# A change to a kernel

A Trainium2 kernel in Tile for eight cores. Each change is traced through the code before it is run; then its result is given, and at the end why.

## The inputs

From the reference program:

~~~python
kernel_name = 'mk_adaln_d1_jaxref_r8_b50e1b'
_drawn_inputs = setup_float32
def setup_float32(seed: int=0):
    np.random.seed(seed)
    _w = jnp.asarray
    def _L0_attn_setup():
        import jax, jax.numpy as jnp
        import numpy as np
        import math
        EPS_LN = 1e-05
        SCALE = 16.0
        def layer_norm(x, g):
            mean = jnp.mean(x, axis=-1, keepdims=True)
            var = jnp.var(x, axis=-1, keepdims=True)
            return (x - mean) * jax.lax.rsqrt(var + EPS_LN) * g
        def l2norm(t):
            n = jnp.linalg.norm(t, axis=-1, keepdims=True)
            return t / jnp.maximum(n, 1e-12)
        key = jax.random.key(0)
        ks = jax.random.split(key, 4)
        b, n, dim, h, dh = (4, 256, 128, 8, 64)
        inner = h * dh
        x = jax.random.normal(ks[0], (b, n, dim), dtype=jnp.float32)
        Wq = jax.random.normal(ks[1], (dim, inner), dtype=jnp.float32) * dim ** (-0.5)
        Wkv = jax.random.normal(ks[2], (dim, 2 * dh), dtype=jnp.float32) * dim ** (-0.5)
        Wout = jax.random.normal(ks[3], (inner, dim), dtype=jnp.float32) * inner ** (-0.5)
        norm_g = jnp.ones((dim,), dtype=jnp.float32)
        out_norm_g = jnp.ones((dim,), dtype=jnp.float32)
        return {'x': x, 'norm_g': norm_g, 'Wq': Wq, 'Wkv': Wkv, 'Wout': Wout, 'out_norm_g': out_norm_g}
    _L0_attn_in = _L0_attn_setup()
    def _L0_ffn_setup():
        import jax, jax.numpy as jnp
        import numpy as np
        B, T, D, E = (4, 128, 128, 8)
        HD = 4 * D
        key = jax.random.key(0)
        k1, k2, k3, k4 = jax.random.split(key, 4)
        std = 0.5 * D ** (-0.5)
        bound = 3.0 ** 0.5 * std
        x = jax.random.normal(k1, (B, T, D), dtype=jnp.float32)
        router_w = jax.random.normal(k2, (E, D), dtype=jnp.float32) * 0.02
        expert_fc = jax.random.uniform(k3, (E, D, HD), dtype=jnp.float32, minval=-bound, maxval=bound)
        expert_proj = jax.random.normal(k4, (E, D, HD), dtype=jnp.float32) * 0.02
        return {'x': x, 'router_w': router_w, 'expert_fc': expert_fc, 'expert_proj': expert_proj}
    _L0_ffn_in = _L0_ffn_setup()
    _L0_c = _w((lambda *s: np.random.randn(*s).astype(np.float32) * 0.05)(8, 128))
    _L0_wmod = _w((lambda *s: np.random.randn(*s).astype(np.float32) * 0.05)(128, 6 * 128) * 128 ** (-0.5))
    _d = {'L0_attn_x': _L0_attn_in['x'], 'L0_attn_norm_g': _L0_attn_in['norm_g'], 'L0_attn_Wq': _L0_attn_in['Wq'], 'L0_attn_Wkv': _L0_attn_in['Wkv'], 'L0_attn_Wout': _L0_attn_in['Wout'], 'L0_attn_out_norm_g': _L0_attn_in['out_norm_g'], 'L0_ffn_router_w': _L0_ffn_in['router_w'], 'L0_ffn_expert_fc': _L0_ffn_in['expert_fc'], 'L0_ffn_expert_proj': _L0_ffn_in['expert_proj'], 'L0_c': _L0_c, 'L0_wmod': _L0_wmod}
    _x0 = _d['L0_attn_x']
    _d['L0_attn_x'] = jax.random.normal(jax.random.fold_in(jax.random.key(0), 1), (8, 1024, 128), dtype=_x0.dtype)
    del _x0
    return _d
def setup_float32(seed=0):
    import zlib
    import numpy as np
    out = dict(_drawn_inputs(seed))
    spreads = {'L0_attn_norm_g': (1.0, 0.2), 'L0_attn_out_norm_g': (1.0, 0.2)}
    factors = {}
    for name, (base, spread) in spreads.items():
        noise = np.random.default_rng([zlib.crc32(name.encode()), seed]).standard_normal(out[name].shape)
        drawn = base * np.exp(spread * noise) if base else spread * noise
        out[name] = jnp.asarray(drawn.astype(out[name].dtype))
    for name, factor in factors.items():
        out[name] = (out[name] * factor).astype(out[name].dtype)
    return out
def setup_inputs():
    return {k: jnp.asarray(v).astype(jnp.bfloat16) for k, v in setup_float32(0).items()}
~~~

## The kernel

This version passes the check below. Parts that the changes do not touch are left out, as marked.

~~~python
import math
from collections import deque
from contextlib import ExitStack
import ml_dtypes
import numpy as np
from concourse import mybir
BF = mybir.dt.bfloat16
F32 = mybir.dt.float32
I16 = mybir.dt.int16
I32 = mybir.dt.int32
ACT = mybir.ActivationFunctionType
ALU = mybir.AluOpType
# ... lines 13 to 16 left out
NB = 4
CAP = 64
# ... lines 19 to 22 left out
def _consts():
    ident = np.eye(128, dtype=np.float32)
    upper = np.triu(np.ones((128, 128), np.float32))
    center = ident - 1.0 / 128.0
# ... lines 27 to 32 left out
    a = np.concatenate([ident, center, upper, sel, rev, part1, pad], axis=1)
    return a.astype(ml_dtypes.bfloat16)
class Handle:
    slot = None
# ... lines 37 to 51 stand in the diff
        self.ev[name] = Handle("dma", time)
    def place(self, task):
        op, prev = task[3], task[4]
        deps = ([prev] if prev is not None else []) if op.deps is None else op.deps
        deps = [self.ev.get(d) if isinstance(d, str) else d for d in deps]
        if None in deps:
            return None
        slot = 0.0
        if op.alloc:
            n, rel = self.pools[op.alloc]
            if len(rel) >= n:
                if rel[len(rel) - n] is None:
                    return None
# ... lines 65 to 70 stand in the diff
        return best
    def run(self):
        live = []
        while True:
            for task in self.tasks:
                task[3] = next(task[2], None)
                if task[3] is not None:
                    live.append(task)
            self.tasks = []
            if not live:
                return
            live.sort(key=lambda k: (k[0], k[1]))
# ... lines 83 to 96 stand in the diff
                rel.append(None)
            for f in op.free:
                p, i = (self.ev[f] if isinstance(f, str) else f).slot
                self.pools[p][1][i] = h.end
            if op.sig:
                self.ev[op.sig] = h
# ... lines 103 to 107 left out
def dv(n, ptr=0, mode=1):
    return 0.07 + n / (960.0 * mode) + 0.06 * ptr
def ac_(n, ap=0):
    return 0.07 + n / 1200.0 + 0.093 * ap
def pe(cols, mm=1, sw=0):
    return max(cols / 2000.0, 0.028 * mm) + 0.11 * sw
def po(n):
    return 0.1 + n * 0.002
def kernel(tc, ins, outs):
# ... lines 117 to 119 left out
    table = nc.inline_tensor(_consts(), name="ctab")
    itable = nc.inline_tensor(np.tile(np.arange(1, 513, dtype=np.int16), (128, 1)), name="itab")
    V, S, G, T = nc.vector, nc.scalar, nc.gpsimd, nc.tensor
# ... lines 123 to 133 stand in the diff
            return ps_m.tile(shape, dt, name="m", tag="m")
        ccol = const("ccol", [128, 1])
        nc.sync.dma_start(out=ccol[:], in_=c[:, :].rearrange("o d -> d o"))
# ... lines 137 to 141 left out
        cons = const("cons", [128, 396])
        nc.sync.dma_start(out=cons[:], in_=table[:, :])
        ident, center, upper = cons[:, 0:128], cons[:, 128:256], cons[:, 256:384]
        sel = cons[:, 384:386]
        rev = cons[:, 386:394]
        part1 = cons[:, 394:395]
        gcol = const("gcol", [128, 1])
        nc.sync.dma_start(out=gcol[:], in_=ins["L0_attn_norm_g"][:].rearrange("(d o) -> d o", o=1))
        w0 = const("w0", [128, 640])
# ... lines 151 to 158 left out
        wout = const("wout", [128, 4, 128])
# ... lines 160 to 173 left out
        es.enter_context(tc.manual_schedule(engines={ET.PE, ET.Activation, ET.DVE, ET.Pool}))
        S.preload_act_table_set("natural_log_exp_and_others")
        order.t["A"] = 1.5
# ... lines 177 to 180 left out
        ones = const("ones", [128, 128])
        G.memset(ones[:], 1.0)
        vA = const("vA", [128, 8, 65])
        G.memset(vA[:, :, 64:65], 1.0)
        def small(name, shape, dt=F32):
            return st.tile(shape, dt, name=name)
        def evac(dst, src, eng):
            if eng == "A":
# ... lines 189 to 199 stand in the diff
        dn = const("dn", [128, 8], F32)
        alph = const("alph", [128, 8], F32)
        rsall = const("rsall", [128, NB, 4, 4], F32)
        rkall = const("rkall", [128, 8])
        a2c, s2c = const("a2c", [128, 1], F32), const("s2c", [128, 1], F32)
        gag, gbf = const("gag", [128, 128]), const("gbf", [128, 128])
        woc = const("woc", [128, 4, 128])
        pjT = const("pjT", [128, 4, 8, 128])
        rT = const("rT", [128, 8])
        partf = const("partf", [128, 1], F32)
        def first_weights():
            cl = small("cl", [128, 1])
            yield Op("V", dv(1), ["ccol"])
# ... lines 213 to 215 left out
            S.activation(ce[:], cl[:], ACT.Exp, scale=-1.0)
            yield Op("V", 0.35, sig="chi")
# ... lines 218 to 220 left out
            V.tensor_tensor(chi[:], cr[:], ccol[:], ALU.mult)
            V.scalar_tensor_tensor(clo[:], cr[:], ccol[:], chi[:], ALU.mult, ALU.subtract)
            h = yield Op("P", 0.15, ["chi", "wm1"], alloc="m")
            mcol = mt([128, 2])
# ... lines 225 to 227 left out
                T.matmul(mcol[:, i : i + 1], w, clo[:], start=False, stop=True)
            yield Op("V", 0.35, [h, "cons", "wm1"], free=[h], sig="silu")
            acol = small("acol", [128, 1])
# ... lines 231 to 280 stand in the diff
            tp = mt([128, 2, 128], BF)
            for i in range(2):
                T.transpose(tp[:, i, :], z[:, i, :], ident)
            yield Op("V", dv(256), free=[h], sig=f"zT{g}")
            V.tensor_copy(zT[:, f0 : f0 + 2, :], tp[:])
        def keys(g):
# ... lines 287 to 299 stand in the diff
            yield Op("V", dv(256) + dv(128) + 2 * dv(2), sig=f"dn{g}")
            V.tensor_reduce(ss[:], sq[:, :, 0:128], AX.X, ALU.add)
            V.tensor_reduce(kn[:], sq[:, :, 128:192], AX.X, ALU.add)
# ... lines 303 to 314 stand in the diff
                kr[:].unsqueeze(2).unsqueeze(3).broadcast_to([128, 2, 2, 64]),
                ALU.mult,
            )
            h = yield Op("P", pe(256, 2), [e2], alloc="m")
            tk = mt([128, 2, 128], BF)
            for i in range(2):
                T.transpose(tk[:, i, :], kh[:, i, :, :].rearrange("p a d -> p (a d)"), ident)
            if lead:
                yield Op("A", ac_(256), [h], free=[h], sig=f"kT{g}")
            else:
                yield Op("V", dv(256), [h], free=[h], sig=f"kT{g}")
            evac(kT[:, fs, :], tk[:], "A" if lead else "V")
        def vals(g, kv, kv_h):
            fs = slice(2 * g, 2 * g + 2)
            yield Op("A", 0.2, [f"dn{g}"])
            S.activation(alph[:, fs], dn[:, fs], ACT.Ln)
            S.activation(alph[:, fs], alph[:, fs], ACT.Exp, scale=-0.5)
            yield Op("V", dv(128), free=[kv_h], sig=f"vA{g}")
            V.tensor_tensor(
                vA[:, fs, 0:64], kv[:, :, 192:256], alph[:, fs].unsqueeze(2).broadcast_to([128, 2, 64]), ALU.mult
            )
        def queries(b, pairs, lead):
            np_ = len(pairs)
            p0 = pairs[0]
# ... lines 339 to 349 stand in the diff
            sq = const(f"sq{b % 2}{p0}", [128, np_, 256])
            if lead:
# ... lines 352 to 358 stand in the diff
                e = yield Op("G", po(256 * np_), [f])
                G.tensor_tensor(sq[:], q_s[:], q_s[:], ALU.mult)
            h = yield Op("P", pe(0, 2 * np_), [e], alloc="m")
            n2 = mt([128, 2, 2 * np_])
            for i in range(np_):
                for t in range(2):
                    T.matmul(n2[:, t, 2 * i : 2 * i + 2], sq[:, i, 128 * t : 128 * t + 128], sel, start=True, stop=True)
            nq = small(f"nq{b}{p0}", [128, 2, 2 * np_])
            yield Op("V", dv(4 * np_), [h, f"dn{b}"], free=[h])
            V.scalar_tensor_tensor(
                nq[:],
                dn[:, f0 : f0 + 2].unsqueeze(2).broadcast_to([128, 2, 2 * np_]),
# ... lines 371 to 387 stand in the diff
                order.ev[f"qT{b}{p}"] = order.ev[f"qT{b}{p0}"]
            V.tensor_tensor(
# ... lines 390 to 396 stand in the diff
                T.matmul(mp[:, 128 * i : 128 * i + 128], clo[:].broadcast_to([128, 128]), wmod[:, o : o + 128], start=False, stop=True)
            for i, o in enumerate((384, 512)):
                T.matmul(mp[:, 256 + i : 257 + i], wmod[:, o : o + 128], chi[:], start=True, stop=False)
                T.matmul(mp[:, 256 + i : 257 + i], wmod[:, o : o + 128], clo[:], start=False, stop=True)
            sg = const("sg", [128, 256], F32)
            mg = const("mg", [128, 256], F32)
            yield Op("V", 0.8)
            V.tensor_scalar(a2c[:], mp[:, 257:258], 1.0, None, ALU.add)
            V.tensor_copy(s2c[:], mp[:, 256:257])
            V.tensor_scalar(sg[:], mp[:, 0:256], 0.0, 2.0, ALU.is_ge, ALU.mult)
            yield Op("V", dv(256), free=[h])
            V.scalar_tensor_tensor(mg[:], sg[:], -1.0, mp[:, 0:256], ALU.add, ALU.mult)
            yield Op("V", 2 * dv(128) + dv(256))
            V.tensor_scalar(mg[:], mg[:], 0.25, None, ALU.max)
            V.scalar_tensor_tensor(gbf[:], sg[:, 128:256], -1.0, mg[:, 128:256], ALU.add, ALU.mult)
            V.scalar_tensor_tensor(mg[:, 0:128], sg[:, 0:128], -1.0, mg[:, 0:128], ALU.add, ALU.mult)
            yield Op("V", dv(128), ["og"], sig="gates")
# ... lines 414 to 429 stand in the diff
            V.tensor_copy(rT[:], rp[:])
            for cc in range(4):
                h = yield Op("P", pe(512, 4), ["wpj"], alloc="m")
                pp = mt([128, 8, 128], BF)
                for e in range(4):
                    T.transpose(pp[:, e, :], wpj0[:, e, 128 * cc : 128 * cc + 128], ident)
                yield Op("P", pe(512, 4))
                for e in range(4, 8):
                    T.transpose(pp[:, e, :], wpj0[:, e, 128 * cc : 128 * cc + 128], ident)
                for q in range(2):
                    yield Op("V", dv(512), [h, "gates"], free=[h] if q else (), sig=f"pj{cc}")
                    V.tensor_tensor(
                        pjT[:, cc, 4 * q : 4 * q + 4, :], pp[:, 4 * q : 4 * q + 4, :],
                        gbf[:].unsqueeze(1).broadcast_to([128, 4, 128]), ALU.mult,
                    )
        units = [(b, p, j) for b in range(NB) for p in range(4) for j in range(4)]
        lead_units = [(0, p, j) for j in range(4) for p in (0, 1)]
        seq = lead_units + [u for u in units if u not in lead_units]
        s_t, pts, o_t = {}, {}, {}
        ons = [const(f"on{b}", [128, 2, 512]) for b in range(NB)]
# ... lines 450 to 456 stand in the diff
                        rows = slice(64 * a, 64 * a + 64)
                        T.matmul(
                            s[:, a, 256 * jj : 256 * jj + 256], kT[rows, 2 * j + jj, :],
                            qT[rows, p, 256 * b : 256 * b + 256], start=True, stop=True,
                        )
        def exps():
            for u in seq:
                yield Op("A", 0.91, [f"s{u}"], alloc="pt", free=[f"s{u}"], sig=f"e{u}")
                pt = pts[u] = ptp.tile([128, 2, 512], BF, name="pt")
                S.activation(pt[:], s_t.pop(u)[:], ACT.Exp, scale=16.0)
        def values():
# ... lines 468 to 474 stand in the diff
                o, pt = o_t[b, p], pts.pop(u)
                for jj in range(2):
                    for a in range(2):
                        for t in range(2):
                            k = 2 * a + t
                            i0 = 256 * jj + 128 * t
                            T.matmul(
                                o[:, k, :], pt[:, a, i0 : i0 + 128], vA[:, 2 * j + jj, :],
                                start=(j == 0 and jj == 0 and k == 0), stop=(j == 3 and jj == 1),
                                skip_group_check=True,
                            )
        def normed():
            for b in range(NB):
                for p in range(4):
                    yield Op("V", 0.5, [f"pv{(b, p, 3)}"], free=[f"pv{(b, p, 0)}"], sig=f"on{b}{p}")
# ... lines 490 to 501 left out
        def pick(tail, n, aps=0, vp=0, mode=1):
            v = ("V", dv(n, vp, mode))
            return [v, ("A", ac_(n, aps))] if tail else [v]
        def out_t(b):
            tail = b == NB - 1
            pool, key = (ps_s, "s") if tail else (ps_m, "m")
            for p in range(4):
                h = yield Op("P", pe(256, 2), [f"on{b}{p}", f"post{b - 2}"] if b > 1 else [f"on{b}{p}"], alloc="m")
                tp = mt([128, 2, 128], BF)
                for t in range(2):
                    T.transpose(tp[:, t, :], ons[b][:, t, 128 * p : 128 * p + 128], ident)
                h = yield Op(pick(tail and p == 3, 256), 0, free=[h], sig=f"oT{b}{p}")
                evac(oTs[b % 2][:, p, :, :], tp[:], h.eng)
# ... lines 515 to 543 left out
                (V if h.eng == "V" else G).tensor_tensor(dst, rl[:], rl[:], ALU.mult)
        def scatter_t(b, eb, csb, pmT):
            h = yield Op("P", pe(512, 4), [f"sl{b}"], alloc="m")
            sr = mt([128, 2, 128])
            for t in range(2):
                T.matmul(sr[:, t, :], csb[:, t : t + 1].broadcast_to([128, 128]), ident, start=True, stop=False)
                T.matmul(sr[:, t, :], eb[:, t : t + 1].broadcast_to([128, 128]), ident, start=False, stop=True)
            dr = const(f"dr{b % 2}", [128, 256], I16)
            yield Op("V", dv(256, 1), free=[h])
            V.tensor_scalar(dr[:], sr[:].rearrange("k t d -> k (t d)"), partf[:], None, ALU.subtract)
            yield Op("V", 4 * dv(256, 0, 4), sig=f"pmT{b}")
            for s in range(4):
                V.tensor_scalar(pmT[:, s, :], dr[:], 128.0 * s, None, ALU.is_equal)
        def flags():
            lim = small("lim", [128, 64])
            ok = small("ok", [128, 72], BF)
            rs = rsall[:].rearrange("k b p i -> k (b p i)")
            yield Op("V", 0.3, [f"on{NB - 1}3"])
# ... lines 562 to 568 stand in the diff
            bad = small("bad", [128, 72])
            yield Op("V", 0.3, free=[h], sig="flag")
# ... lines 571 to 574 left out
        def send(src, b):
            with tc.collective(replica_groups=[list(range(8))], shared_outs=[every[b][:]], sems=1) as cc:
                (recv,) = cc.sems
                cc.remote_dma_broadcast_einops(every[b][:], src, remote_sem=recv, repeat="R p f -> S p R f")
                cc.wait_inc(recv, 16, acquire=[every[b][:]])
            nc.sync.dma_start(
# ... lines 581 to 586 stand in the diff
            pool, key = (ps_s, "s") if tail else (ps_m, "m")
            oT = oTs[i2]
            def wt(name, shape, dt=BF):
                return const(f"{name}{i2}", shape, dt)
            def alloc(shape, dt=F32):
                return pool.tile(shape, dt, name=key, tag=key)
            deps = [f"oT{b}3", "woc"]
            if b > 1:
                deps.append(f"post{b - 2}")
            h = yield Op("P", pe(1024, 8), deps, alloc=key)
# ... lines 597 to 602 left out
            yield Op("V", 0.56)
            for t in range(2):
# ... lines 605 to 611 stand in the diff
            yield Op("V", 2 * dv(128, 1), deps=None if b else [h, "gates"], free=[h])
            for t in range(2):
                V.scalar_tensor_tensor(xg[:, t, :], op[:, t, :], r[:, t : t + 1], gag[:], ALU.mult, ALU.mult)
            yield Op("V", dv(256, 0, 2) + 0.56)
            V.tensor_tensor(x2[:], xg[:], x_sb[:, 2 * b : 2 * b + 2, :], ALU.add)
            mv2 = small(f"mv2{b}", [128, 2, 2])
            b62 = small(f"b62{b}", [128, 2, 6])
            for t in range(2):
# ... lines 620 to 626 stand in the diff
            for t in range(2):
                V.tensor_scalar(z2[:, t, :], x2[:, t, :], mv2[:, t, 0:1], r2[:, t : t + 1], ALU.subtract, ALU.mult)
            h = yield Op("P", pe(256, 2), alloc=key)
            hp = alloc([128, 2, 128], BF)
            for t in range(2):
                T.transpose(hp[:, t, :], z2[:, t, :], ident)
            h2T = wt("h2T", [128, 2, 128])
            h = yield Op(pick(tail, 256, 2, 2), 0, free=[h])
            if h.eng == "A":
                S.activation(h2T[:], hp[:], ACT.Identity, scale=a2c[:], bias=s2c[:])
            else:
                V.tensor_scalar(h2T[:], hp[:], a2c[:], s2c[:], ALU.mult, ALU.add)
            h = yield Op("P", 0.06, deps=None if b else [h, "rT"], alloc=key)
# ... lines 640 to 659 left out
            csb = rkall[:, 2 * b : 2 * b + 2]
            sl = small(f"sl{i2}", [128, 2])
            yield Op("V", 0.35, free=[h], sig=f"sl{b}")
            V.tensor_scalar(eb[:], m2[:], -float(CAP), 8.0 * CAP, ALU.mult, ALU.add)
            V.tensor_tensor(mc[:], cum[:], oh[:], ALU.mult)
# ... lines 665 to 668 left out
            order.add(prio_post + 0.5, scatter_t(b, eb, csb, pmT))
            if tail:
                order.add(prio_post + 0.6, flags())
            pm = wt("pm", [128, 2, 512])
# ... lines 673 to 714 stand in the diff
                for s in range(4):
                    T.matmul(fo[:, t, :], pmT[:, s, 128 * t : 128 * t + 128], ys[:, s, :], start=(s == 0), stop=(s == 3))
            y = ys_last if tail else wt("y", [128, 256])
            yield Op("V", dv(256), [h, "flag"] if tail else None, free=[h])
            V.tensor_tensor(
                y[:, 0:256], fo[:].rearrange("k t d -> k (t d)"), x2[:].rearrange("k t d -> k (t d)"), ALU.add
# ... lines 721 to 727 stand in the diff
        order.add(-1, queries(0, (0,), True))
        order.add(-0.5, queries(0, (1,), True))
        order.add(0, exps())
# ... lines 731 to 749 stand in the diff
        fi = const("fi", [1, 1], I32)
        V.tensor_scalar(fi[:], fl[:], 0.5, None, ALU.is_gt)
        flag = nc.values_load(fi[:], min_val=0, max_val=1)
        with tc.If(flag > 0):
            for b in range(NB):
                for t in range(2):
                    f = 2 * b + t
                    on = const("r_on", [128, 512])
                    for hd in range(8):
                        p, rows = hd // 2, slice(64 * (hd % 2), 64 * (hd % 2) + 64)
                        s = ps_s.tile([128, 2, 512], F32, name="s")
                        for i in range(2):
                            T.matmul(
                                s[:, i, :], qT[rows, p, 128 * f : 128 * f + 128],
                                kT[rows, 4 * i : 4 * i + 4, :].rearrange("d f t -> d (f t)"), start=True, stop=True,
# ... lines 765 to 767 left out
                        V.tensor_scalar(m[:], m[:], -16.0, None, ALU.mult)
                        pr = const("r_p", [128, 8, 128])
                        S.activation(
                            pr[:].rearrange("k f t -> k (f t)"), s[:].rearrange("k a t -> k (a t)"), ACT.Exp,
                            scale=16.0, bias=m[:],
# ... lines 773 to 804 left out
                    z2 = const("r_z2", [128, 128])
# ... lines 806 to 815 left out
                    V.tensor_tensor(eq[:], eq[:], rev, ALU.mult)
# ... lines 817 to 820 left out
                    for e in range(8):
                        hh = mt([128, 4, 128])
                        for cc in range(4):
                            T.matmul(hh[:, cc, :], wfc[:, e, 128 * cc : 128 * cc + 128], h2T[:], start=True, stop=True)
                        rl = const("r_rl", [128, 4, 128])
                        V.tensor_scalar(rl[:], hh[:], 0.0, None, ALU.max)
                        V.tensor_tensor(rl[:], rl[:], rl[:], ALU.mult)
                        yp = mt([128, 128])
                        for cc in range(4):
                            T.matmul(yp[:], rl[:, cc, :], pjT[:, cc, e, :], start=(cc == 0), stop=(cc == 3))
                        V.scalar_tensor_tensor(acc[:], yp[:], oh[:, e : e + 1], acc[:], ALU.mult, ALU.add)
                    y = const(f"r_y{b}", [128, 258 if b == NB - 1 else 256])
                    V.tensor_copy(y[:, 128 * t : 128 * t + 128], acc[:])
                if b == NB - 1:
                    V.memset(y[:, 256:258], 0.0)
                send(y[:], b)
~~~

## The check

Each version is built for the chip and then run in the instruction-level simulator with its race detector on. The run must end, and the outputs must be finite and agree with the reference within bounds. A version can fail by a data race, a semaphore race, a deadlock, NaN or inf, wrong values, a read of memory that it has not written, or a refusal by the build. The simulator fills memory that was never written with NaN and refuses most reads of bytes that still belong to an earlier tile. Tile gives a tile its slot at its first write; tiles of one tag take their slots in the order in which the code first writes them, while other ready work may be reordered; a deadlock over slots is found when the kernel is built.

## Change 1, to the kernel above

~~~diff
--- before.py
+++ after.py
@@ -37,15 +37,22 @@
     def __init__(self, eng, end):
         self.eng, self.end = eng, end
 class Op:
-    def __init__(self, eng, dur, deps=None, alloc=None, free=(), sig=None):
+    def __init__(self, eng, dur, deps=None, alloc=None, free=(), sig=None, mode="full"):
+        self.mode = mode
         self.alts = eng if isinstance(eng, list) else [(eng, dur)]
         self.deps, self.alloc, self.free, self.sig = deps, alloc, free, sig
+def rank(q):
+    prio, op = q[1][0], q[1][3]
+    if q[2] == "A" and q[3] < 0.6:
+        return min(prio, -0.2)
+    return min(prio, 1.5) if op.free else prio
 class Order:
     def __init__(self, pools):
         self.t = {"P": 0.0, "A": 0.0, "V": 0.0, "G": 0.0}
         self.pools = {k: (n, []) for k, n in pools.items()}
         self.ev = {}
         self.tasks = []
+        self.mode = "full"
     def add(self, prio, gen):
         self.tasks.append([prio, len(self.tasks), gen, None, None])
     def at(self, name, time):
@@ -65,6 +72,8 @@
                 slot = rel[len(rel) - n] + HOP
         best = None
         for eng, dur in op.alts:
+            if eng == "P" and op.mode != self.mode:
+                dur += 0.11
             s = max([slot, self.t[eng]] + [d.end + (0.0 if d.eng in (eng, "dma") else HOP) for d in deps])
             if best is None or s + dur < best[0] + best[3]:
                 best = (s, task, eng, dur)
@@ -83,14 +92,16 @@
             cands = [q for q in map(self.place, live) if q]
             assert cands, [(k[0], k[3].alts, k[3].deps, k[3].alloc) for k in live]
             best = min(cands, key=lambda q: q[0])
-            for q in cands:
-                if q[2] == best[2] and q[1][0] < best[1][0] and q[0] < best[0] + 0.6 * best[3]:
+            for q in sorted(cands, key=rank):
+                if q[2] == best[2] and rank(q) < rank(best) and q[0] < best[0] + min(0.25, 0.6 * best[3]):
                     best = q
                     break
             start, task, eng, dur = best
             op = task[3]
             h = Handle(eng, start + dur)
             self.t[eng] = h.end
+            if eng == "P":
+                self.mode = op.mode
             if op.alloc:
                 rel = self.pools[op.alloc][1]
                 h.slot = (op.alloc, len(rel))
@@ -123,11 +134,11 @@
     with ExitStack() as es:
         cp = es.enter_context(tc.sbuf_pool(name="const", bufs=1))
         st = es.enter_context(tc.sbuf_pool(name="stat", bufs=1))
-        ptp = es.enter_context(tc.sbuf_pool(name="pt", bufs=8))
+        ptp = es.enter_context(tc.sbuf_pool(name="pt", bufs=16))
         ps_s = es.enter_context(tc.psum_pool(name="ps_s", bufs=2))
         ps_o = es.enter_context(tc.psum_pool(name="ps_o", bufs=1))
         ps_m = es.enter_context(tc.psum_pool(name="ps_m", bufs=3))
-        order = Order({"s": 2, "o": 1, "m": 3, "pt": 8})
+        order = Order({"s": 2, "o": 1, "m": 3, "pt": 16})
         def const(name, shape, dt=BF):
             return cp.tile(shape, dt, name=name)
         def mt(shape, dt=F32):
@@ -189,11 +200,10 @@
                 S.activation(dst, src, ACT.Copy)
             else:
                 V.tensor_copy(dst, src)
+        scol, ucol = const("scol", [128, 1]), const("ucol", [128, 1])
         chi, clo = const("chi", [128, 1]), const("clo", [128, 1])
         acw = const("acw", [128, 768])
         bq = const("bq", [128, 4], F32)
-        brow = const("brow", [128, 256])
-        G.memset(brow[:], 0.0)
         zT = const("zT", [128, 8, 128])
         kT = const("kT", [128, 8, 128])
         qT = const("qT", [128, 4, 1024])
@@ -231,50 +241,50 @@
             V.tensor_scalar(acol[:], mcol[:, 1:2], 1.0, None, ALU.add)
             aC = const("aC", [128, 128])
             V.tensor_scalar(aC[:], center, acol[:], None, ALU.mult)
-            scol = const("scol", [128, 1])
             V.tensor_copy(scol[:], mcol[:, 0:1])
             h = yield Op("P", 0.2, alloc="m")
             K = mt([128, 132])
             T.matmul(K[:, 0:128], center, aC[:], start=True, stop=True)
             T.matmul(K[:, 128:129], center, scol[:], start=True, stop=True)
-            yield Op("V", 0.5, [h, "gcol"])
+            yield Op("V", 0.45, [h, "gcol"])
             gK = const("gK", [128, 128])
             V.tensor_scalar(gK[:], K[:, 0:128], gcol[:], None, ALU.mult)
-            ucol = const("ucol", [128, 1])
             V.tensor_scalar(ucol[:], K[:, 128:129], gcol[:], None, ALU.mult)
             e = yield Op("A", ac_(128), [h], free=[h])
             S.activation(acw[:, 512:640], K[:, 0:128], ACT.Copy)
-            h = yield Op("P", 0.9, ["wkv", "wq", e], alloc="s")
+            h2 = yield Op("P", 0.12, ["wkv", e], alloc="m")
+            wk_ = mt([128, 132])
+            T.matmul(wk_[:, 0:128], gK[:], w0[:, 512:640], start=True, stop=True)
+            h = yield Op("P", 0.6, ["wq"], alloc="s")
             wp = ps_s.tile([128, 2, 512], F32, name="s")
-            T.matmul(wp[:, 1, 0:128], gK[:], w0[:, 512:640], start=True, stop=True)
-            T.matmul(wp[:, 1, 128:256], scol[:].broadcast_to([128, 128]), center, start=True, stop=True)
-            T.matmul(wp[:, 1, 256:384], ucol[:].broadcast_to([128, 128]), w0[:, 512:640], start=True, stop=True)
+            for p in range(4):
+                T.matmul(wk_[:, 128 + p : 129 + p], w0[:, 128 * p : 128 * p + 128], ucol[:], start=True, stop=True)
             T.matmul(wp[:, 0, :], gK[:], w0[:, 0:512], start=True, stop=True)
-            for p in range(4):
-                T.matmul(wp[:, 1, 384 + p : 385 + p], w0[:, 128 * p : 128 * p + 128], ucol[:], start=True, stop=True)
-            yield Op("A", ac_(128), [h], sig="acw_kv")
-            S.activation(acw[:, 640:768], wp[:, 1, 0:128], ACT.Copy)
-            e = yield Op("V", dv(256), [h], sig="brow")
-            V.tensor_copy(brow[0:1, :], wp[0:1, 1, 128:384])
-            yield Op("V", dv(4), [h], sig="bq")
-            V.tensor_copy(bq[:], wp[:, 1, 384:388])
-            yield Op("A", ac_(512), [h], free=[h], sig="acw_q")
-            S.activation(acw[:, 0:512], wp[:, 0, :], ACT.Copy)
+            yield Op("A", ac_(128), [h2], sig="acw_kv")
+            S.activation(acw[:, 640:768], wk_[:, 0:128], ACT.Copy)
+            yield Op("V", dv(4), [h], free=[h2], sig="bq")
+            V.tensor_copy(bq[:], wk_[:, 128:132])
+            yield Op("V", dv(256), [h], sig="acw_q0")
+            V.tensor_copy(acw[:, 0:256], wp[:, 0, 0:256])
+            order.add(2, late_weights(h, wp))
+        def late_weights(h, wp):
+            yield Op("A", ac_(256), ["hksq0"], free=[h], sig="acw_q1")
+            S.activation(acw[:, 256:512], wp[:, 0, 256:512], ACT.Copy)
         def tokens(g):
             f0 = 2 * g
             mv = small(f"mv0_{g}", [128, 2, 2])
             b6 = small(f"b60_{g}", [128, 2, 6])
-            yield Op("V", 0.56, ["x0" if g == 0 else "x1"])
+            yield Op("V", 0.66, ["x0"] if g == 0 else ["x1", f"z{g - 1}"])
             for i in range(2):
                 V.bn_stats(b6[:, i, :], x_sb[:, f0 + i, :])
             for i in range(2):
                 V.bn_aggr(mv[:, i, :], b6[:, i, :])
             r = small(f"r0_{g}", [128, 2])
-            yield Op("A", 0.3)
+            yield Op("A", 0.43)
             S.activation(r[:], mv[:, :, 1], ACT.Ln, bias=epst[:])
             S.activation(r[:], r[:], ACT.Exp, scale=-0.5)
             z = const(f"z{g}", [128, 2, 128])
-            yield Op("V", 2 * dv(128, 2, 4))
+            yield Op("V", 2 * dv(128, 2, 4), sig=f"z{g}")
             for i in range(2):
                 V.tensor_scalar(z[:, i, :], x_sb[:, f0 + i, :], mv[:, i, 0:1], r[:, i : i + 1], ALU.subtract, ALU.mult)
             h = yield Op("P", pe(256, 2), alloc="m")
@@ -287,13 +297,15 @@
             f0 = 2 * g
             fs = slice(f0, f0 + 2)
             lead = g == 0
-            kv_h = yield Op("P", pe(1024, 4), ["acw_kv", "brow", f"zT{g}"], alloc="m")
-            kv = mt([128, 2, 256])
+            kv_h = yield Op("P", pe(1024, 4), ["acw_kv", f"zT{g}"], alloc="s" if lead else "m")
+            kv = ps_s.tile([128, 2, 256], F32, name="s") if lead else mt([128, 2, 256])
             for i in range(2):
-                T.matmul(kv[:, i, :], zT[:, f0 + i, :], acw[:, 512:768], start=True, stop=False)
-                T.matmul(kv[:, i, :], ones[:], brow[:], start=False, stop=True)
+                T.matmul(kv[:, i, 0:128], zT[:, f0 + i, :], acw[:, 512:640], start=True, stop=False)
+                T.matmul(kv[:, i, 0:128], scol[:].broadcast_to([128, 128]), center, start=False, stop=True)
+                T.matmul(kv[:, i, 128:256], zT[:, f0 + i, :], acw[:, 640:768], start=True, stop=False)
+                T.matmul(kv[:, i, 128:256], ucol[:].broadcast_to([128, 128]), w0[:, 512:640], start=False, stop=True)
             sq = const(f"hksq{g}", [128, 2, 192])
-            yield Op("A", ac_(384))
+            yield Op("A", ac_(384), sig=f"hksq{g}")
             S.activation(sq[:], kv[:, :, 0:192], ACT.Square)
             ss = small(f"ss{g}", [128, 2])
             kn = small(f"kn{g}", [128, 2])
@@ -303,12 +315,12 @@
             V.tensor_scalar(dn[:, fs], ss[:], 1.0 / 128.0, EPS, ALU.mult, ALU.add)
             V.scalar_tensor_tensor(kn[:], dn[:, fs], 1e-24, kn[:], ALU.mult, ALU.max)
             kr = small(f"kr{g}", [128, 2])
-            e = yield Op("A", 0.3)
+            e = yield Op("A", 0.43)
             S.activation(kr[:], kn[:], ACT.Ln, scale=2.0**20)
             S.activation(kr[:], kr[:], ACT.Exp, scale=-0.5, bias=k10[:])
             kh = const(f"kh{g}", [128, 2, 2, 64])
             e2 = yield Op("V", dv(256), [e], sig=f"kh{g}")
-            order.add(0.5 if lead else 3, vals(g, kv, kv_h))
+            order.add(2.6, vals(g, kv, kv_h))
             V.tensor_tensor(
                 kh[:],
                 kv[:, :, 128:192].unsqueeze(2).broadcast_to([128, 2, 2, 64]),
@@ -339,11 +351,12 @@
             f0 = 2 * b
             cols = slice(256 * b, 256 * b + 256)
             zt = zT[:, f0 : f0 + 2, :].rearrange("p f t -> p (f t)")
-            deps = ["acw_q", f"zT{b}"]
+            deps = [f"acw_q{p0 // 2}", f"zT{b}"]
             if b:
                 deps.append("qT02" if b == 1 else f"qT{b - 1}{p0}")
-            h = yield Op("P", pe(256 * np_, np_), deps, alloc="m")
-            qp = mt([128, np_, 256])
+            po_ = p0 == 0 and lead
+            h = yield Op("P", pe(256 * np_, np_), deps, alloc="o" if po_ else "m")
+            qp = ps_o.tile([128, np_, 256], F32, name="o") if po_ else mt([128, np_, 256])
             for i, p in enumerate(pairs):
                 T.matmul(qp[:, i, :], acw[:, 128 * p : 128 * p + 128], zt, start=True, stop=True)
             q_s = const(f"q_s{b % 2}{p0}", [128, np_, 256])
@@ -352,7 +365,7 @@
                 e = yield Op("A", np_ * ac_(256, 1), [h, "bq"])
                 for i, p in enumerate(pairs):
                     S.activation(sq[:, i, :], qp[:, i, :], ACT.Square, bias=bq[:, p : p + 1])
-            f = yield Op("V", np_ * dv(256, 1), [h, "bq"], free=[h])
+            f = yield Op("V", np_ * dv(256, 1), [h, e, "bq"] if lead else [h, "bq"], free=[h])
             for i, p in enumerate(pairs):
                 V.tensor_scalar(q_s[:, i, :], qp[:, i, :], bq[:, p : p + 1], None, ALU.add)
             if not lead:
@@ -371,17 +384,29 @@
                 1e-24 / 256.0, n2[:], ALU.mult, ALU.max,
             )
             rq = small(f"rq{b}{p0}", [128, 2, 2 * np_], BF)
-            yield Op("A", 0.3)
+            yield Op("A", 0.43)
             S.activation(nq[:], nq[:], ACT.Ln, scale=2.0**20)
             S.activation(rq[:], nq[:], ACT.Exp, scale=-0.5, bias=k10[:])
-            h = yield Op("P", pe(256 * np_, 4 * np_, 2), alloc="m")
+            if not lead:
+                rqx = const(f"rqx{b % 2}{p0}", [128, 4 * np_, 64])
+                yield Op("G", po(128 * np_))
+                G.tensor_copy(
+                    rqx[:], rq[:].rearrange("k t a -> k (t a)").unsqueeze(2).broadcast_to([128, 4 * np_, 64])
+                )
+            h = yield Op("P", pe(256 * np_, 2 * np_), alloc="m", mode="col" if lead else "full")
             rb = mt([128, np_, 2, 128])
             for i in range(np_):
                 for t in range(2):
-                    for a in range(2):
+                    if lead:
+                        for a in range(2):
+                            T.matmul(
+                                rb[64 * a : 64 * a + 64, i, t, :],
+                                rq[:, t, 2 * i + a : 2 * i + a + 1].broadcast_to([128, 64]), ident, start=True, stop=True,
+                            )
+                    else:
+                        k = 2 * np_ * t + 2 * i
                         T.matmul(
-                            rb[64 * a : 64 * a + 64, i, t, :], rq[:, t, 2 * i + a : 2 * i + a + 1].broadcast_to([128, 64]), ident,
-                            start=True, stop=True,
+                            rb[:, i, t, :], rqx[:, k : k + 2, :].rearrange("k a d -> k (a d)"), ident, start=True, stop=True
                         )
             yield Op("V", dv(256 * np_), free=[h], sig=f"qT{b}{p0}")
             for p in pairs:
@@ -390,7 +415,7 @@
                 qT[:, p0 : p0 + np_, cols], q_s[:], rb[:].rearrange("k p t d -> k p (t d)"), ALU.mult
             )
         def mod_rows():
-            h = yield Op("P", pe(512, 8), ["silu", "wm2"], alloc="m")
+            h = yield Op("P", pe(512, 8), ["silu", "wm2", "qT01"], alloc="m")
             mp = mt([128, 260])
             for i, o in enumerate((256, 640)):
                 T.matmul(mp[:, 128 * i : 128 * i + 128], chi[:].broadcast_to([128, 128]), wmod[:, o : o + 128], start=True, stop=False)
@@ -414,16 +439,16 @@
             V.tensor_tensor(gag[:], mg[:, 0:128], og[:], ALU.mult)
         def prep_out():
             ws = small("ws", [128, 4])
-            yield Op("V", dv(512), ["wout"])
+            yield Op("V", dv(512), ["wout", "qT01"])
             V.tensor_reduce(ws[:], wout[:], AX.X, ALU.add)
             yield Op("V", dv(4))
             V.tensor_scalar(ws[:], ws[:], 1.0 / 128.0, None, ALU.mult)
             yield Op("G", po(512), sig="woc")
             G.tensor_tensor(woc[:], wout[:], ws[:].unsqueeze(2).broadcast_to([128, 4, 128]), ALU.subtract)
         def prep_experts():
-            yield Op("V", dv(1), ["cons"])
+            yield Op("V", dv(1), ["qT01"])
             V.tensor_copy(partf[:], part1)
-            h = yield Op("P", 0.05, ["rw"], alloc="m")
+            h = yield Op("P", 0.05, alloc="m")
             rp = mt([128, 8], BF)
             T.transpose(rp[:], rw0[:], ident[0:8, 0:8])
             yield Op("V", dv(8), free=[h], sig="rT")
@@ -450,7 +475,7 @@
         def scores():
             for u in seq:
                 b, p, j = u
-                yield Op("P", pe(512, 4, 1), [f"kT{j}", f"qT{b}{p}"], alloc="s", sig=f"s{u}")
+                yield Op("P", pe(512, 4), [f"kT{j}", f"qT{b}{p}"], alloc="s", sig=f"s{u}", mode="row")
                 s = s_t[u] = ps_s.tile([128, 2, 512], F32, name="s")
                 for jj in range(2):
                     for a in range(2):
@@ -468,7 +493,7 @@
             for u in units:
                 b, p, j = u
                 yield Op(
-                    "P", pe(520, 8, 1), [f"e{u}", f"vA{j}"], alloc="o" if j == 0 else None, free=[f"e{u}"], sig=f"pv{u}"
+                    "P", pe(520, 8), [f"e{u}", f"vA{j}"], alloc="o" if j == 0 else None, free=[f"e{u}"], sig=f"pv{u}"
                 )
                 if j == 0:
                     o_t[b, p] = ps_o.tile([128, 4, 65], F32, name="o")
@@ -562,7 +587,7 @@
             V.tensor_scalar(lim[:], rs, 1e-30, None, ALU.is_ge)
             V.scalar_tensor_tensor(ok[:, 0:64], rs, 1e20, lim[:], ALU.is_le, ALU.mult)
             yield Op("V", 0.1, [f"sl{NB - 1}"])
-            V.tensor_scalar(ok[:, 64:72], rkall[:], float(CAP), None, ALU.is_le)
+            V.tensor_scalar(ok[:, 64:72], rkall[:], 0.5 * float(CAP), None, ALU.is_le)
             h = yield Op("P", 0.05, alloc="m")
             cnt = mt([128, 72])
             T.matmul(cnt[:], ones[:], ok[:], start=True, stop=True)
@@ -581,6 +606,11 @@
                 out=out[:, :, :].rearrange("r (p f) d -> p r f d", f=8)[:, :, 2 * b : 2 * b + 2, :],
                 in_=every[b][:, :, 0:256].rearrange("p r (f d) -> p r f d", f=2),
             )
+        def evac_y(b, base, n, yp, ys, h, y0, tail):
+            h = yield Op(pick(tail, 128 * n), 0, [h], free=[y0], sig=f"ys{b}{base // 2}")
+            if n == 4:
+                order.ev[f"ys{b}1"] = h
+            evac(ys[:, base : base + n, :], yp[:], h.eng)
         def post(b):
             tail = b == NB - 1
             i2 = b % 2
@@ -605,7 +635,7 @@
                 V.bn_stats(b6[:, t, :], op[:, t, :])
             for t in range(2):
                 V.bn_aggr(mv[:, t, :], b6[:, t, :])
-            yield Op("A", 0.3)
+            yield Op("A", 0.43)
             r = ln_scale(mv, f"r1{b}")
             xg = wt("xg", [128, 2, 128])
             x2 = wt("x2", [128, 2, 128])
@@ -620,7 +650,7 @@
                 V.bn_stats(b62[:, t, :], x2[:, t, :])
             for t in range(2):
                 V.bn_aggr(mv2[:, t, :], b62[:, t, :])
-            yield Op("A", 0.3)
+            yield Op("A", 0.43)
             r2 = ln_scale(mv2, f"r2{b}")
             z2 = wt("z2", [128, 2, 128])
             yield Op("V", 2 * dv(128, 2, 4))
@@ -673,42 +703,45 @@
             yield Op("V", 2 * dv(512, 1, 4))
             for t in range(2):
                 V.tensor_scalar(pm[:, t, :], iota[:], sl[:, t : t + 1], None, ALU.is_equal)
-            h = yield Op("P", pe(1024, 2), alloc=key)
-            xp = alloc([128, 512])
-            for t in range(2):
-                T.matmul(xp[:], z2[:, t, :], pm[:, t, :], start=(t == 0), stop=(t == 1))
             xs = wt("xs", [128, 512])
-            g0 = h
-            for q in range(2):
-                qs = slice(256 * q, 256 * q + 256)
-                h = yield Op(pick(tail, 256, 2, 2), 0, [g0], free=[g0] if q else (), sig=f"xs{b}{q}")
+            parts = []
+            for qs in (slice(0, 256), slice(256, 512)) if tail else (slice(0, 512),):
+                h = yield Op("P", pe(2 * (qs.stop - qs.start), 2), alloc=key)
+                xp = alloc([128, qs.stop - qs.start])
+                for t in range(2):
+                    T.matmul(xp[:], z2[:, t, :], pm[:, t, qs], start=(t == 0), stop=(t == 1))
+                parts.append((qs, h, xp))
+            for q, (qs, h, xp) in enumerate(parts):
+                h = yield Op(pick(tail, qs.stop - qs.start, 2, 2), 0, [h], free=[h], sig=f"xs{b}{q}")
+                if not tail:
+                    order.ev[f"xs{b}1"] = h
                 if h.eng == "A":
-                    S.activation(xs[:, qs], xp[:, qs], ACT.Identity, scale=a2c[:], bias=s2c[:])
+                    S.activation(xs[:, qs], xp[:], ACT.Identity, scale=a2c[:], bias=s2c[:])
                 else:
-                    V.tensor_scalar(xs[:, qs], xp[:, qs], a2c[:], s2c[:], ALU.mult, ALU.add)
+                    V.tensor_scalar(xs[:, qs], xp[:], a2c[:], s2c[:], ALU.mult, ALU.add)
             r2s = wt("r2s", [128, 8, 4, CAP])
             for s in range(4):
                 order.add(prio_post + 0.1 * s, ffn(b, s, xs, r2s, pool, key, tail))
             ys = wt("ys", [128, 4, 128])
-            okey, opool = ("o", ps_o) if tail else (key, pool)
-            first = True
             for s in range(4):
                 deps = [f"sq{b}{s}", "pj3"] if tail else [f"sq{b}{k}" for k in range(4)] + ["pj3"]
-                h = yield Op("P", pe(512, 8, 1), deps, alloc=okey if first else None)
-                if first:
-                    y0 = h
-                    yp = opool.tile([128, 4, 128], F32, name=okey, tag=okey)
-                    first = False
+                if s % 2 == 0 and (tail or s == 0):
+                    okey, opool = ("o", ps_o) if tail and s else ("m", ps_m)
+                    h = y0 = yield Op("P", pe(512, 8), deps, alloc=okey, mode="col")
+                    yp = opool.tile([128, 2 if tail else 4, 128], F32, name=okey, tag=okey)
+                    base = s
+                else:
+                    h = yield Op("P", pe(512, 8), deps, mode="col")
                 for cc in range(4):
                     for i in range(2):
                         e = 2 * s + i
                         T.matmul(
-                            yp[CAP * i : CAP * i + CAP, s, :], r2s[:, e, cc, :], pjT[:, cc, e, :],
+                            yp[CAP * i : CAP * i + CAP, s - base, :], r2s[:, e, cc, :], pjT[:, cc, e, :],
                             start=(cc == 0), stop=(cc == 3),
                         )
-            for q in range(2):
-                h2 = yield Op(pick(tail, 256), 0, [h], free=[y0] if q else (), sig=f"ys{b}{q}")
-                evac(ys[:, 2 * q : 2 * q + 2, :], yp[:, 2 * q : 2 * q + 2, :], h2.eng)
+                if s == 3 or (tail and s == 1):
+                    n = s + 1 - base
+                    order.add(prio_post, evac_y(b, base, n, yp, ys, h, y0, tail))
             h = yield Op("P", pe(1024, 8), [f"ys{b}0", f"ys{b}1", f"pmT{b}"], alloc=key)
             fo = alloc([128, 2, 128])
             for t in range(2):
@@ -721,7 +754,7 @@
             )
             yield Op("G", 0.6, sig=f"post{b}")
             send(y[:], b)
-        prio_post = 6
+        prio_post = 0.5
         order.add(-2, first_weights())
         order.add(-1, tokens(0))
         order.add(-1, keys(0))
@@ -731,19 +764,19 @@
         order.add(1, scores())
         order.add(2, normed())
         for g in range(1, 4):
-            order.add(-0.4 + 0.1 * g, tokens(g))
-            order.add(-0.4 + 0.1 * g, keys(g))
+            order.add(2.1 + 0.1 * g, tokens(g))
+            order.add(2.1 + 0.1 * g, keys(g))
         order.add(3, queries(0, (2, 3), False))
-        order.add(4, values())
+        order.add(2.05, values())
         for b in range(1, NB):
-            order.add(5, queries(b, (0, 1), False))
-            order.add(5, queries(b, (2, 3), False))
+            order.add(0.8, queries(b, (0, 1), False))
+            order.add(0.8, queries(b, (2, 3), False))
         for b in range(NB):
-            order.add(prio_post - 1 + b * 0.01, out_t(b))
+            order.add(prio_post + b * 0.01, out_t(b))
             order.add(prio_post + b * 0.01, post(b))
-        order.add(8, mod_rows())
-        order.add(8, prep_out())
-        order.add(8, prep_experts())
+        order.add(3, mod_rows())
+        order.add(3.1, prep_out())
+        order.add(3.2, prep_experts())
         order.run()
         fl = const("fl", [1, 1], F32)
         V.tensor_reduce(fl[:], every[NB - 1][0:1, :, 256], AX.X, ALU.max)
~~~

### Trace

1. Hunks in order.
 - `Op.mode`, `rank`, `Order.mode`: host-side scheduling only.
 - `pt` 8 to 16 in the pool and in `Order`.
 - `scol`, `ucol` hoisted; `brow` gone.
 - `first_weights`: new `wk_` (tag m), `wp` (tag s), `late_weights`; signals `acw_q0`, `acw_q1`.
 - `tokens`: chained by `z{g}`.
 - `keys`: lead `kv` moves to tag s; bias comes from two more accumulating matmuls.
 - `queries`: lead `qp` for p0=0 moves to tag o; new `rqx` on GpSimd.
 - `mod_rows`, `prep_out`, `prep_experts`: new dependencies.
 - `flags`: limit becomes `0.5 * float(CAP)`.
 - `post`: split `xp`, split `yp`, `evac_y`; priorities change.

2. Scheduler. `rank` reads `q[1][0]`, `q[1][3]`, `q[2]`, `q[3]`, matching the tuple `(s, task, eng, dur)`. Only the choice among placeable operations changes. Readiness is still `None in deps` and the unfreed-slot test, so no operation is emitted ahead of a named dependency.

3. Space. A `pt` tile is 2·512·2 = 2048 bytes per partition, so the growth is 16 KiB. The full SBUF sum cannot be formed from the printed lines. The large printed tiles (`pjT` 8 KiB, `qT` 8 KiB, `ons` 8 KiB, two `r2s` at 4 KiB each) stay far below the roughly 208 KiB the Trainium skill gives as usable. PSUM is 2·2 + 1 + 3 = 8 banks, unchanged.

4. `wk_`. Gram weights fill columns 0:128, then four one-column products fill 128:132. Each matmul is a complete start/stop group, so clearing the bank's bits harms no open sum. The Activation read of 0:128 and the Vector read of 128:132 are both emitted after all five matmuls. `free=[h2]` sits on the `bq` operation, placed after `acw_kv`, so both readers precede reuse. `ucol` is written in the Vector step before any use.

5. Are all of `acw`'s columns written before they are read? 0:256 by Vector under `acw_q0`, 256:512 by `late_weights` under `acw_q1`, 512:640 and 640:768 by Activation. Queries wait on `acw_q{p0 // 2}`: p0=0 gives 0, p0=1 gives 0 (columns 128:256), p0=2 gives 1 (256:512). Every reader lands inside its half.

6. Do the s slots deadlock? `wp` is index 0, since `acw_kv` follows its allocation; lead `kv` is index 1. The first score is index 2 and needs index 0 freed by `late_weights`, which needs only `hksq0`, that is, `kv` written and squared. The second score needs index 1, freed by `vals(0)`, which needs `dn0` and no slot. No cycle. `vals` is added only once `kh` is being emitted, so every `kv` reader precedes the release.

7. `kv` arithmetic. `kv[:, i, 0:128]` starts, accumulates `scol` against `center` and stops; then 128:256 starts. That start clears the bank's bits, as the PSUM page says, but columns 0:128 are already complete and their data stays. For i=1 the same holds in columns 256:512 of the bank. The added term is sum over k of `scol[k]*center[k,n]` in every output row, and `ucol` times `w0` for the second half: the same two products that `brow` held in row 0. Values agree, with one bf16 rounding fewer.

8. Lead `qp` for p0=0 in tag o. [128,1,256] fp32 is 1 KiB. The Square is emitted before the biased copy, because both are steps of one generator; the copy frees the slot. The first `values` allocation needs `e(0,0,0)`, hence `qT00`, hence this query. The order in tag o is therefore fixed.

9. `rqx`. For np_=2, `rq` is [128,2,4], flattened to index 4t + 2i + a. The matmul uses k = 4t + 2i and takes k:k+2, 128 columns with a=0 in the first 64 and a=1 in the last 64. At t=1, i=1, k=6 and 6:8 is the end of 8 entries. The output row m holds the scale of head 2i + (m≥64), as the two 64-row matmuls gave. GpSimd reads and writes SBUF only. Tag `rqx02` recurs at b=2, whose query waits on `qT12`, itself behind `qT02`.

10. Dropped dependencies `rw` and `cons`. These are `Order` events; Tile still orders the DMA writes before the reads. `partf` is written after `qT01`, while its reader `scatter_t` waits on `sl{b}`, inside a block's post stage; in post(0) that comes behind the wait on `rT`, which is signalled after `partf` is written. Posts with b≥1 name no `gates` or `rT`. Could post(1) read `gag` unwritten? It needs `on13`, after 32 exponentials at 0.91, while `mod_rows` can go from `qT01`; it would have to be starved for more than 20 µs. P work per unit is about 0.52 plus up to 0.22 of mode switching, leaving gaps, and preemption needs a rival within 0.25. Very unlikely, though not closed by an explicit dependency.

11. `xp`. Non-tail: one 512-column piece, signal `xs{b}0`, with `xs{b}1` aliased to it before another task runs. Tail: two 256-column pieces take both s slots; each is freed by a Vector or Activation operation that allocates nothing. `s2c` and `a2c` use is unchanged.

12. `yp`. Non-tail: base 0, four blocks, one bank, n=4, both `ys` events set. Tail: s=0,1 in tag m with base 0 and signal `ys30`; s=2,3 in tag o with base 2 and signal `ys31`. Block index s-base is 0,1,0,1 in a two-block tile. The two open groups cover partitions 0:64 and 64:128, separate quadrants, so their starts do not clear each other. Tag o is free after `normed` has read the last output. The final matmul waits on both events.

13. `flags`. `rkall` carries the per-token rank, since `csb` is added to the expert offset `eb` to form a slot. With 256 tokens over 8 experts the mean is 32, so some rank above 32 is nearly certain and the flag is raised. Does that spoil results? The flag, sent in columns 256:258 and reduced by maximum over all ranks, makes every core enter `tc.If(flag > 0)`. There all blocks are recomputed without capacity and sent again. The printed part uses `qT`, `kT`, `pjT`, `wfc`, which stay valid. The middle lines are left out. The limit is stricter, never looser, so overflow beyond 64 cannot slip by.

14. Is re-sending into `every[b]` safe? `send` is the same routine inside `tc.collective`, and the wait acquires `every[b]`. Whether a peer's earlier output copy is held off rests on the collective's ready signals, which are not printed in detail. This is the main residual risk, together with the recomputation's omitted lines.

15. Weighing. No certain fault was found. The riskiest new access is `kv` in the shared s slots, closed by `free=[kv_h]` in `vals` being emitted after the `kh` read. The forced fallback costs time and exposes code that the printed lines show only in part. The forecast is a pass, with a data race in the fallback's second send or wrong values there as the alternatives.

Verdict before the run: it passes the check (chance of passing: 73 in 100).

### Result

The version read memory that it had not written, or went out of bounds.

~~~text
concourse.bass_interp.WorkerFailure: Worker process crashed during simulation: 1 (exit code 1)
Worker 1 raised RuntimeError: Attempt to read data for sbuf tensor r_y0_3345 (id: 427) accessed memory that's potentially conflicting with
- r_y0_2938 (line 143, id: 374)
~~~

## Trying a fix

The message comes from worker 1: a read through r_y0_3345 meets bytes still held by r_y0_2938, made at line 143, which is `const`. In the fallback, `y = const(f"r_y{b}", ...)` stands inside `for t in range(2)`. For b=0, t=0 fills columns 0:128 of the first tile; t=1 takes a second tile of the same tag and fills only 128:256. `send(y[:], b)` then reads 0:128 as well. The fallback ran because the change halved the limit in `flags` to 32: ranks 33 to 64 still have places in an expert's CAP=64 slots, as `eb` steps by CAP. A repair must give both halves one tile per b and flag only ranks beyond CAP. Moving the tile alone would keep the false overflow; the limit alone would keep the broken send.

~~~diff
--- before.py
+++ after.py
@@ -588,5 +588,5 @@
             V.scalar_tensor_tensor(ok[:, 0:64], rs, 1e20, lim[:], ALU.is_le, ALU.mult)
             yield Op("V", 0.1, [f"sl{NB - 1}"])
-            V.tensor_scalar(ok[:, 64:72], rkall[:], 0.5 * float(CAP), None, ALU.is_le)
+            V.tensor_scalar(ok[:, 64:72], rkall[:], float(CAP), None, ALU.is_le)
             h = yield Op("P", 0.05, alloc="m")
             cnt = mt([128, 72])
@@ -786,4 +786,5 @@
         with tc.If(flag > 0):
             for b in range(NB):
+                y = const(f"r_y{b}", [128, 258 if b == NB - 1 else 256])
                 for t in range(2):
                     f = 2 * b + t
@@ -863,5 +864,4 @@
                             T.matmul(yp[:], rl[:, cc, :], pjT[:, cc, e, :], start=(cc == 0), stop=(cc == 3))
                         V.scalar_tensor_tensor(acc[:], yp[:], oh[:, e : e + 1], acc[:], ALU.mult, ALU.add)
-                    y = const(f"r_y{b}", [128, 258 if b == NB - 1 else 256])
                     V.tensor_copy(y[:, 128 * t : 128 * t + 128], acc[:])
                 if b == NB - 1:
~~~

One tile per b now receives columns 0:128 and 128:256 before the send, plus 256:258 for the last block, and no tag grows. With the limit at 64 again, the version before the change shows these inputs pass, so the fallback should be skipped. What remains is the rescheduled main path: wrong values there could have been hidden by the crash, and `gates` before post(1) rests on order alone. A pass is likely. Chance of passing: 88 in 100.

The patched version passed the check.

The run confirms that the patched version passes, which was not tried on a chip. One tile per b cures the fault in the source, but with the limit back at 64 the arm was most likely skipped, so this pass does not prove that hunk. The patch gives up the stricter limit. "A repair must" also "flag only ranks beyond CAP" is false: a lower limit only makes more inputs take the fallback, which recomputes every block. That ranks 33 to 64 occur rests on left-out lines.

## Why change 1 failed

In a pool with `bufs=1`, such as `const`, a tile's slot passes to the next tile of its tag at that tile's first write, and the simulator refuses most reads of bytes that still belong to the earlier one; both rules come from the check. The same lines stood in the kernel before the change. The limit of 64 evidently kept the flag down and the arm unrun, though no printed value shows it.

On a chip only the checker's objection seems to be lost (not run): same slot, same shape, and no printed write touches columns 0:128 in between, so the right bytes lie there.

The trace in hindsight. Step 13 went wrong. It saw that the flag would be raised and that every core would enter the fallback, then checked only `qT`, `kT`, `pjT` and `wfc`, and put the remaining risk on omitted lines. The deciding lines were printed: the `y` tile made at the depth of the t loop, its copy of one half per trip, and `send(y[:], b)` after the loop. The trace never asked whether `y` was one buffer across both trips.

Step 14 asked only whether sending twice into `every[b]` was safe. The patched version most likely skips the arm, so its pass does not answer that. Step 15's alternatives, a data race or wrong values, named the right region but neither the access nor the kind of failure. Step 15 also called `kv` in the shared s slots the riskiest new access; that access is unchanged in the patched version, which passed.

To carry over. When a change makes a rarely taken arm run, trace that arm's tiles as new code. In particular, check whether a tile created inside a loop is written in part on each trip and read whole after the loop.
